# A change to a kernel

A Trainium2 kernel in raw Bass. Each change is traced through the code before it is run; then its result is given, and at the end why.

## The inputs

From the reference program:

~~~python
kernel_name = 'mk_xattn_ffn_d1_seqx_r4_f8a158'
~~~

The reference program's inputs, by name, type and shape:

~~~text
x: float32 [16, 112, 512]
ctx_2048: float32 [16, 375, 512]
mask_BxS2_bk0: bool [16, 375]
L0_ffn_gate_weight: float32 [64, 512]
L0_ffn_gate_up_proj: float32 [64, 384, 512]
L0_ffn_down_proj: float32 [64, 512, 192]
L0_ffn_similarity: float32 [64, 64]
~~~

## The kernel

This version passes the check below. Parts that the changes do not touch are left out, as marked.

~~~python
from contextlib import ExitStack
import concourse.bass as bass
from concourse import mybir
ALU = mybir.AluOpType
ACT = mybir.ActivationFunctionType
AX = mybir.AxisListType.X
F32 = mybir.dt.float32
F32R = mybir.dt.float32r
BF16 = mybir.dt.bfloat16
I32 = mybir.dt.int32
U32 = mybir.dt.uint32
U8 = mybir.dt.uint8
P = 128
B, T, D = 16, 112, 512
M, MK = 375, 3
MC = 128
MP = MK * MC
DK = D // P
E, TOPK, SELK = 64, 8, 4
THRESH = 0.5
F = 192
FR = F - P
TOK = B * T
LIST_PARTS = (2048, 16)
LIST = sum(LIST_PARTS)
FILLED = 1920
GROUPS = 5
LINE = 16
BLANKS = 128
PADS = 512
OVER = 128
PAD_LIST = E * LIST
ENTERS = T * TOPK // P
NSENT = TOPK - SELK
MAX_OVER = 128
OVER_STEPS = TOK // OVER
SIZES = [(2, 3, 128), (8, 3, 112), (7, 3, 96), (17, 2, 128), (16, 2, 112), (12, 2, 96), (1, 2, 80)]
RANKED = [(nt, m) for n, nt, m in SIZES for _ in range(n)]
STATIC = len(RANKED)
CAP_STEPS = []
# ... lines 41 to 45 left out
TILES_BEFORE = [sum(nt for nt, m in RANKED[:u]) for u in range(STATIC + 1)]
SUM_TILES = [sum(nt for nt, m in RANKED[i::2]) for i in range(2)]
WIDE = max(nt * m for nt, m in RANKED)
# ... lines 49 to 51 left out
XS, CTXS, MASKS, STORED = 6, 3, 4, 3
assert STATIC == E - 1
EPS = 1e-5
SCALE = float(D) ** -0.5
NEG = 1e30
LOW_KEY = -87.33
class At:
    def __init__(self, n):
        self.n = n
        self.par, self.turn = n % 2, n // 2
        self.four, self.turn4 = n % 4, n // 4
    def on(self, ring):
        return self.n % ring
    def nth(self, ring):
        return self.n // ring
    def __sub__(self, lag):
        return At(self.n - lag)
class Unit:
    def __init__(self, n, g=None):
        self.loop = g is not None
        self.slot = n
        self.nt, self.m = RANKED[n] if n < STATIC else (1, OVER)
        self.rows = self.nt * self.m
        self.n = n if g is None else g + n
        self.t0 = TILES_BEFORE[n] if g is None else g + TILES_BEFORE[n]
        self.tile = TILES_BEFORE[n]
    def on(self, ring):
        return self.slot % ring
    def turn(self, ring):
        return self.n // ring if not self.loop else self.n - self.slot + self.slot // ring
    def turn_of_tile(self, ring, t):
        earlier = sum(1 for v in range(self.slot) if v % ring == self.slot % ring and RANKED[v][0] > t)
        return earlier if not self.loop else self.n - self.slot + earlier
    def sums(self):
        return self.slot % 2
    def landed(self, back):
        upto = max(self.slot - back + 1, 0)
        tiles = sum(nt for v, (nt, m) in enumerate(RANKED[:upto]) if v % 2 == (self.slot - back) % 2)
        return tiles * 16
    def landed_before(self):
        tiles = sum(nt for v, (nt, m) in enumerate(RANKED[:self.slot]) if v % 2 == self.slot % 2)
        return tiles * 16 if not self.loop else (self.n - self.slot + tiles) * 16
    def units_freed(self, ring):
        return self.n if self.loop else max(self.n - ring + 1, 0)
    def tiles_freed(self, ring):
        return self.t0 if self.loop else TILES_BEFORE[max(self.n - ring + 1, 0)]
def program(nc, x, ctx, ctxT, mask, gwT, w1, w2a, w2b, sim, out):
    table = nc.dram_tensor("list_table", (PAD_LIST + BLANKS, LINE), I32, kind="Internal").ap()
    second = nc.dram_tensor("second_sum", (TOK, D), F32, kind="Internal").ap()
    normed = nc.dram_tensor("normed_tokens", (TOK, D), F32, kind="Internal").ap()
    with ExitStack() as stack:
        def sb(name, shape, dt=F32):
            return stack.enter_context(nc.sbuf_tensor(name, shape, dt))
        def two(name, shape, dt=F32):
            return [sb(f"{name}{i}", shape, dt) for i in range(2)]
        early = ExitStack()
        def sb1(name, shape, dt=F32):
            return early.enter_context(nc.sbuf_tensor(name, shape, dt))
        def two1(name, shape, dt=F32):
            return [sb1(f"{name}{i}", shape, dt) for i in range(2)]
        def rstd_tiles(name):
            return {k: early.enter_context(nc.sbuf_tensor(f"rstd_{name}_{k}", [T, 1], F32)) for k in ("var", "log", "rough", "square", "half", "exact")}
        def sem(name):
            return stack.enter_context(nc.semaphore(name))
        def sems(name, n):
            return [sem(f"{name}{i}") for i in range(n)]
        def sem2(name):
            return [sem(f"{name}{i}") for i in range(2)]
        bank = [stack.enter_context(nc.psum_tensor(f"bank{i}", [P, 512], F32)) for i in range(8)]
# ... lines 121 to 138 left out
        row = sb("row", [P, 1])
        zeros = sb("zeros", [P, D])
        blank = sb("blank", [P, BLANKS, LINE], I32)
        sim_s = sb("sim_s", [E, E])
# ... lines 143 to 211 left out
        const_pool = sem("const_pool"); const_dve = sem("const_dve"); const_in = sem("const_in")
# ... lines 213 to 216 left out
        c_norm = sem("c_norm"); c_normed = sem("c_normed"); c_renorm = sem("c_renorm"); xn_s = sem("xn_s"); xn2_s = sem("xn2_s"); madd_s = sem("madd_s"); c_score = sem("c_score"); c_resid = sem("c_resid")
        c_top = sem("c_top"); c_place = sem("c_place"); c_slots = sem("c_slots")
        xnT_ps = sem("xnT_ps"); score_ps = sem("score_ps"); pT_ps = sem("pT_ps"); read_ps = sem("read_ps")
        xn2T_ps = sem("xn2T_ps"); logit_ps = sem("logit_ps"); place_ps = sem("place_ps"); spread_ps = sem("spread_ps")
# ... lines 221 to 232 left out
        NORM, NORMED, SCORE, RESID, RENORM, TOP, PLACE, SLOTS = 1, 1, 1, 2, 1, 2, 1, 1
        def split_wait(eng, s, value):
            wait(eng, s, value)
            if not isinstance(value, int):
                eng.sem_inc(spacer, 1)
        def wait(eng, s, value):
            if not isinstance(value, int) or value > 0:
                eng.wait_ge(s, value)
        class Chain:
            count = 0
            def __init__(self, eng, s, told, n):
                self.eng, self.s, self.told, self.base, self.c = eng, s, told, n * told, 0
# ... lines 245 to 257 left out
            def done(self):
                assert self.c == self.told, (self.c, self.told)
            @staticmethod
            def start_again(eng):
                if Chain.count:
                    eng.wait_ge(linked, Chain.count)
                    eng.sem_clear(linked)
                Chain.count = 0
        def taking_turns(slot, *stages):
            going = []
            batches(slot, *((lag, lambda b, stage=stage: going.append(stage(b))) for lag, stage in stages))
            while going:
                going = [chain for chain in going if next(chain, "ended") != "ended"]
        def phase1(eng, body):
            for n in range(-3, B + 5):
                body(At(n))
        def batches(slot, *stages):
            for lag, stage in stages:
                b = slot - lag
                if 0 <= b.n < B:
                    stage(b)
        LAST = Unit(STATIC)
        def turned(u, t):
            return bank[3 + (u.tile + t) % 2][:, 0:DK * u.m].rearrange("p (c t) -> p c t", c=DK)
        def y_bank(u, t):
            return bank[5 + (u.tile + t) % 3]
        def freed_before(u, t, ring):
            return u.t0 + t if u.loop else max(u.t0 + t - ring + 1, 0)
        def stage(do, n, *args):
            if 0 <= n < STATIC:
                do(Unit(n), *args)
        def early_stage(do, n, *args):
            if 0 <= n <= STATIC:
                do(Unit(n), *args)
        def overs_of(eng):
            eng.wait_ge(c_plan, PLAN)
            return eng.value_load(prow[0:1, NOVERS:NOVERS + 1], min_val=1, max_val=MAX_OVER - 1)
        def over_loop(eng, late, early):
            overs = overs_of(eng)
            with eng.Fori(0, overs) as g:
                late(Unit(STATIC, g))
                early(Unit(STATIC, g + 1))
            return overs
        block = stack.enter_context(nc.Block())
        @block.sync
        def _(sp):
            CLEAR_AT = [B - 1, B, B + 1]
            def load_x(b):
                wait(sp, c_resid, (b.n - XS) * RESID + 1)
                sp.dma_start(xa[b.on(XS)][:], x[b.n]).then_inc(x_in[b.on(XS)], 16)
            def load_mask(b):
                wait(sp, madd_s, b.n - MASKS + 1)
                sp.dma_start(mask_s[b.on(MASKS)][:], mask[b.n:b.n + 1].broadcast_to([T, M])).then_inc(mask_in[b.on(MASKS)], 16)
            def load_ctxT(b):
                wait(sp, score_ps, b.n - CTXS + 1)
                sp.dma_start(ctxT_s[b.on(CTXS)][:], ctxT[b.n]).then_inc(ctxT_in[b.on(CTXS)], 16)
            def load_ctx(b):
                wait(sp, read_ps, b.n - CTXS + 1)
                sp.dma_start(ctx_s[b.on(CTXS)][:], ctx[b.n]).then_inc(ctx_in[b.on(CTXS)], 16)
            def store(b):
                sp.wait_ge(c_resid, b.n * RESID + 1)
                sp.dma_start(out[b.n * T:(b.n + 1) * T, :], x1[b.on(STORED)][:]).then_inc(x1_out[b.on(STORED)], 16)
            def store_normed(b):
                sp.wait_ge(xn2_s, b.n + 1)
                sp.dma_start(normed[b.n * T:(b.n + 1) * T, :], xn2[b.on(STORED)][:]).then_inc(xn2_out[b.on(STORED)], 16)
            def fill_lists(i):
                done = filled[i // (FILLED // BLANKS // GROUPS)]
                quarter = P // (PADS // BLANKS)
                source = blank[i % (PADS // BLANKS) * quarter:(i % (PADS // BLANKS) + 1) * quarter].rearrange("p n c -> p (n c)")
                per_expert = table[0:PAD_LIST].rearrange("(e n) c -> e (n c)", e=E)
                for e in range(0, E, quarter):
                    sp.dma_start(per_expert[e:e + quarter, i * BLANKS * LINE:(i + 1) * BLANKS * LINE], source).then_inc(done, 16)
            def clear_sum(i):
                sp.dma_start(second[i * P:(i + 1) * P, :], zeros[:, 0:D]).then_inc(cleared_sum, 16)
            def slot(s):
                if s.n in CLEAR_AT:
# ... lines 334 to 348 left out
            def weights_of(u):
                at = bass.ds(u.n - STATIC + 2 * E + MAX_OVER, 1) if u.loop else (
                    slice(E + u.n, E + u.n + 1) if u.n < STATIC else slice(2 * E + MAX_OVER, 2 * E + MAX_OVER + 1))
                return sp.value_load(prow[0:1, at], min_val=0, max_val=E - 1)
# ... lines 353 to 365 left out
            def load_w1(u):
                split_wait(sp, w1l_s, u.units_freed(RAW1))
                e = weights_of(u)
                for i in range(W1_PARTS):
                    part = slice(i * W1_PART, (i + 1) * W1_PART)
                    sp.dma_start(raw1[u.on(RAW1)][:, part], w1[bass.ds(e, 1), :, part].rearrange("a p f -> (a p) f")
                                 ).then_inc(w1_in[u.on(RAW1)], 16)
            def load_w2(u):
                split_wait(sp, w2l_s, u.units_freed(2))
                e = weights_of(u)
                sp.dma_start(raw2[u.on(2)][:, 0, :], w2a[bass.ds(e, 1)].rearrange("a p f -> (a p) f")).then_inc(w2_in[u.on(2)], 16)
                sp.dma_start(raw2[u.on(2)][0:FR, 1, :], w2b[bass.ds(e, 1)].rearrange("a p f -> (a p) f")).then_inc(w2_in[u.on(2)], 16)
# ... lines 378 to 393 left out
            def next_over(u):
                load_list(u)
                load_w1(u)
                load_w2(u)
# ... lines 398 to 406 left out
        def _(pool):
            nc.gpsimd.memset(ident[:], 0.0).then_inc(cleared, 1)
            pool.wait_ge(cleared, 1)
            nc.gpsimd.affine_select(out=ident[:], in_=ident[:], compare_op=ALU.not_equal, fill=1.0, base=0,
                                    pattern=[[-1, P]], channel_multiplier=1).then_inc(const_pool, 1)
            nc.gpsimd.memset(zeros[:], 0.0).then_inc(const_pool, 1)
            nc.gpsimd.memset(blank[:], 0).then_inc(cleared, 1)
            for i in range(4):
# ... lines 415 to 459 left out
            def enter(b):
                for i in range(GROUPS):
                    if b.n == i * (FILLED // GROUPS) // T:
                        pool.wait_ge(filled[i], ((FILLED // BLANKS // GROUPS) * 2 + (i == 0)) * 16)
                split_wait(pool, c_slots, (b.n + 1) * SLOTS)
                for k in range(ENTERS):
                    pool.indirect_dma_start(table, bass.IndirectOffsetOnAxis(ap=slot8[b.four][:, k:k + 1], axis=0),
                                            token[b.four][:, k, :], None).then_inc(tabled[b.four], 16)
# ... lines 468 to 474 left out
            def gather(u):
                split_wait(pool, list_in[u.on(LISTS)], (u.turn(LISTS) + 1) * 16)
                split_wait(pool, xT_ps, u.tiles_freed(XGS))
                for t in range(u.nt):
                    pool.indirect_dma_start(xg[u.on(XGS)][0:u.m, t, :], None, normed,
                                            bass.IndirectOffsetOnAxis(ap=lists[u.on(LISTS)][0:u.m, t, 0:1], axis=0),
                                            bounds_check=TOK - 1, oob_is_err=False).then_inc(gathered[u.on(XGS)][t], 16)
            def scatter(u):
                split_wait(pool, scattered[u.sums()], u.landed_before())
                for t in range(u.nt):
                    split_wait(pool, ys_s, u.t0 + t + 1)
                    pool.indirect_dma_start((out, second)[u.sums()], bass.IndirectOffsetOnAxis(ap=lists[u.on(LISTS)][0:u.m, t, 0:1], axis=0),
                                            ys[u.on(2)][0:u.m, t, :], None, compute_op=ALU.add, bounds_check=TOK - 1, oob_is_err=False
                                            ).then_inc(scattered[u.sums()], 16)
# ... lines 489 to 494 left out
            def keep_list(u):
                split_wait(pool, scattered[u.sums()], u.landed_before())
                nc.gpsimd.tensor_copy(over_list[:], lists[u.on(LISTS)][:, 0, 0:1]).then_inc(kept, 1)
                nc.gpsimd.tensor_copy(over_wt[:], lists[u.on(LISTS)][:, 0, 1:2].bitcast(F32)).then_inc(kept, 1)
            def scatter_over(u):
                split_wait(pool, kept, (u.n - STATIC + 1) * KEPT)
                split_wait(pool, ys_s, u.t0 + 1)
                pool.indirect_dma_start(second, bass.IndirectOffsetOnAxis(ap=over_list[:], axis=0),
                                        ys[u.on(2)][0:u.m, 0, :], None, compute_op=ALU.add, bounds_check=TOK - 1, oob_is_err=False
                                        ).then_inc(scattered[u.sums()], 16)
# ... lines 505 to 513 left out
        def _(dve):
            v = nc.vector
            def norm(b):
                ch = Chain(dve, c_norm, NORM, b.n)
                dve.wait_ge(x_in[b.on(XS)], (b.nth(XS) + 1) * 16)
                wait(dve, xn_s, b.n)
                yield from ch.link(v.bn_stats(st_a[:], xa[b.on(XS)][:]))
                yield from ch.link(v.bn_aggr(mv_a[:], st_a[:]))
                yield from ch.link(v.tensor_scalar(rstd_a["var"][:], mv_a[:, 1:2], EPS, None, ALU.add), tell=True)
                ch.done()
            def newton(ch, r):
                yield from ch.link(v.tensor_tensor(r["square"][:], r["rough"][:], r["rough"][:], ALU.mult))
                yield from ch.link(v.tensor_scalar(r["half"][:], r["square"][:], r["var"][:], -0.5, ALU.mult, ALU.mult))
                yield from ch.link(v.scalar_tensor_tensor(r["exact"][:], r["half"][:], 1.5, r["rough"][:], ALU.add, ALU.mult))
            def normed_x(b):
                ch = Chain(dve, c_normed, NORMED, b.n)
                dve.wait_ge(rough_a, (b.n + 1) * 2)
                yield from newton(ch, rstd_a)
                yield from ch.link(v.tensor_scalar(shift_a[:], mv_a[:, 0:1], -1.0, rstd_a["exact"][:], ALU.mult, ALU.mult), tell=True)
                ch.done()
            def norm_and_scale(b):
                yield from norm(b)
                yield from normed_x(b)
            def score(b):
                ch = Chain(dve, c_score, SCORE, b.n)
                dve.wait_ge(madd_s, b.n + 1)
                dve.wait_ge(score_ps, b.n + 1)
                wait(dve, probs_sb, b.n - 1)
                wait(dve, c_resid, (b.n - 1) * RESID)
                yield from ch.link(v.scalar_tensor_tensor(sc[b.par][:], bank[1][0:T, 0:M], SCALE, madd[b.par][:], ALU.mult, ALU.add))
                yield from ch.link(v.tensor_reduce(nmax[b.par][:], sc[b.par][:], AX, ALU.max, negate=True), tell=True)
                ch.done()
# ... lines 546 to 558 left out
            def renormed_x(b):
                ch = Chain(dve, c_renorm, RENORM, b.n)
                dve.wait_ge(rough_c, (b.n + 1) * 2)
                wait(dve, xn2_s, b.n)
                yield from newton(ch, rstd_c)
                yield from ch.link(v.tensor_scalar(shift_c[:], mv_c[:, 0:1], -1.0, rstd_c["exact"][:], ALU.mult, ALU.mult), tell=True)
                ch.done()
# ... lines 566 to 603 left out
            def publish(b):
                ch = Chain(dve, c_slots, SLOTS, b.n)
                dve.wait_ge(spread_ps, b.n + 1)
                wait(dve, tabled[b.four], b.turn4 * ENTERS * 16)
                yield from ch.link(v.tensor_scalar(slot8[b.four][:], bank[7][:, 0:ENTERS], -1.0, float(PAD_LIST), ALU.mult, ALU.add))
                yield from ch.link(v.tensor_copy(token[b.four][:, :, 1].bitcast(F32), bank[7][:, ENTERS:2 * ENTERS]))
                yield from ch.link(v.tensor_scalar(token[b.four][:, :, 0], token[b.four][:, :, 0], 4 * T, None, ALU.add), tell=True)
                ch.done()
# ... lines 612 to 635 left out
            def turns(*chains):
                going = list(chains)
                while going:
                    going = [c for c in going if next(c, "ended") != "ended"]
            def remap():
                yield from ch.link(v.tensor_scalar(prim[:], bank[0][0:E, 0:E], 0.0, None, ALU.is_gt))
                yield from ch.link(v.tensor_scalar(pen[:], prim[:], -1.0, NEG, ALU.add, ALU.mult))
                yield from ch.link(v.tensor_tensor(candm[:], sime[:], prim[:], ALU.mult))
                yield from ch.link(v.tensor_tensor(cand[:], candm[:], pen[:], ALU.add))
                yield from ch.link(v.max(best[:], cand[:]))
                yield from ch.link(v.max_index(bidx[:], best[:], cand[:]))
                yield from ch.link(v.tensor_copy(bidxf[:], bidx[:, 0:1]))
                yield from ch.link(v.scalar_tensor_tensor(repl[:], best[:, 0:1], THRESH, rep[:], ALU.is_ge, ALU.mult))
                yield from ch.link(v.tensor_tensor(diff[:], bidxf[:], row[0:E], ALU.subtract))
                yield from ch.link(v.scalar_tensor_tensor(of_expert[:, 2:3], diff[:], repl[:], row[0:E], ALU.mult, ALU.add), tell=True)
            def ranks():
                yield from ch.link(v.tensor_copy(tot[:], bank[0][0:E, 80:81]))
                yield from ch.link(v.scalar_tensor_tensor(all_keys[:], bank[0][0:E, 128:192], float(E), col[0:E, 0:E], ALU.mult, ALU.subtract))
                yield from ch.link(v.tensor_scalar(own_key[:], tot[:], float(E), row[0:E], ALU.mult, ALU.subtract))
                yield from ch.link(v.tensor_scalar(ahead[:], all_keys[:], own_key[:], None, ALU.is_gt))
                yield from ch.link(v.tensor_reduce(rank[:], ahead[:], AX, ALU.add))
                yield from ch.link(v.tensor_scalar(perm[:], col[0:E, 0:E], rank[:], None, ALU.is_equal))
            def replaceable():
                yield from ch.link(v.tensor_copy(cp[:], bank[0][0:E, 64:65]))
                yield from ch.link(v.tensor_copy(of_expert[:, 1:2], bank[0][0:E, 80:81]))
                yield from ch.link(v.tensor_tensor(sec[:], of_expert[:, 1:2], cp[:], ALU.is_gt))
                yield from ch.link(v.tensor_scalar(rep[:], cp[:], 0.0, sec[:], ALU.is_le, ALU.mult))
            def static_rows():
                yield from ch.link(v.tensor_copy(prow[:, 0:2 * E], bank[0][0:1, 256:256 + 2 * E]), tell=True)
            def overs():
                yield from ch.link(v.tensor_copy(of_rank[:], bank[0][0:E, 192:196]))
                yield from ch.link(v.tensor_scalar(over_is[:], over_thr[:], of_rank[:, 1:2], None, ALU.is_lt))
                yield from ch.link(v.tensor_reduce(nover[:], over_is[:], AX, ALU.add))
                yield from ch.link(v.tensor_scalar(nover_b[:], ones_b[0:E, 0:16], nover[:], None, ALU.mult), tell=True)
            def over_rows():
                yield from ch.link(v.tensor_copy(cum[:], bank[0][0:E, 208:209]))
                yield from ch.link(v.tensor_tensor(before_[:], cum[:], nover[:], ALU.subtract))
                yield from ch.link(v.scalar_tensor_tensor(entry[:], of_rank[:, 0:1], float(LIST), cap[:], ALU.mult, ALU.add))
                yield from ch.link(v.tensor_scalar(begun[:], col[0:E, :], before_[:], None, ALU.is_ge))
                yield from ch.link(v.scalar_tensor_tensor(owns[:], col[0:E, :], cum[:], begun[:], ALU.is_lt, ALU.mult))
                yield from ch.link(v.scalar_tensor_tensor(first[:], before_[:], -float(OVER), entry[:], ALU.mult, ALU.add))
                yield from ch.link(v.tensor_scalar(of_rank[:, 3:4], first[:], -float(PAD_LIST), None, ALU.add), tell=True)
            def over_row_values():
                yield from ch.link(v.tensor_scalar(prow[:, NOVERS:NOVERS + 1], bank[0][0:1, 224:225], 1.0, None, ALU.max))
                yield from ch.link(v.tensor_tensor(over_at[:], plan_row[0:1, 384:512], over_row[:], ALU.mult))
                yield from ch.link(v.scalar_tensor_tensor(prow[:, 2 * E:2 * E + MAX_OVER], plan_row[0:1, 0:MAX_OVER], float(PAD_LIST),
                                                          over_at[:], ALU.add, ALU.add))
                yield from ch.link(v.tensor_copy(prow[:, 2 * E + MAX_OVER:2 * E + 2 * MAX_OVER],
                                                 plan_row[0:1, MAX_OVER:2 * MAX_OVER]), tell=True)
            def slot(s):
                Chain.start_again(dve)
                if s.n == TOTALS_AT + 1:
                    dve.wait_ge(plan_ps, 1)
                    turns(place_entries(s - 4), replaceable(), ranks(), remap())
                else:
                    taking_turns(s, (4, place_entries), (3, top), (-1, norm_and_scale), (2, renormed_x))
                taking_turns(s, (0, score))
                if s.n == 0:
                    constants()
                taking_turns(s, (1, resid))
                taking_turns(s, (4, publish))
# ... lines 697 to 705 left out
            def h_gate(u):
                W = u.rows
                dve.wait_ge(silu_s, u.n * 2 + 1)
                dve.wait_ge(gu_ps, u.n * 3 + 2)
                wait(dve, hh_s, u.n)
                wait(dve, hl_s, u.n)
                v.tensor_tensor(h[:, 0, 0:W], sg[:, 0, 0:W], bank[1][:, 0:W], ALU.mult).then_inc(h_s, 1)
            def h_rest(u):
                W = u.rows
                dve.wait_ge(silu_s, u.n * 2 + 2)
                dve.wait_ge(gu_ps, u.n * 3 + 3)
                v.tensor_tensor(h[0:FR, 1, 0:W], sg[0:FR, 1, 0:W], bank[2][FR:P, 0:W], ALU.mult).then_inc(h_s, 1)
                v.tensor_tensor(h[FR:P, 1, 0:W], sg[0:FR, 1, 0:W], bank[2][FR:P, 0:W], ALU.mult).then_inc(h_s, 1)
            def h_low(u):
                W = u.rows
                dve.wait_ge(h_s, u.n * 3 + 3)
                dve.wait_ge(hh_s, u.n + 1)
                wait(dve, y_ps, u.tiles_freed(2))
                v.tensor_tensor(hl[u.on(2)][:, :, 0:W], h[:, :, 0:W], hh[u.on(2)][:, :, 0:W].bitcast(F32),
                                ALU.subtract).then_inc(hl_s, 1)
            def x_low(u, ts):
                wait(dve, gu_ps, u.units_freed(2) * 3)
                for t in ts:
                    if t < u.nt:
                        dve.wait_ge(xh_s, u.t0 + t + 1)
                        part = slice(t * u.m, (t + 1) * u.m)
                        v.tensor_tensor(xl[u.on(2)][:, :, part], turned(u, t),
                                        xh[u.on(2)][:, :, part].bitcast(F32), ALU.subtract).then_inc(xl_s, 1)
            def w1_low(u):
                dve.wait_ge(w1h_s, u.n + 1)
                wait(dve, gu_ps, u.units_freed(2) * 3)
                v.tensor_tensor(w1l[u.on(2)][:].rearrange("p c f -> p (c f)"), raw1[u.on(RAW1)][:],
                                w1h[u.on(2)][:].rearrange("p c f -> p (c f)").bitcast(F32), ALU.subtract).then_inc(w1l_s, 1)
            def w2_low(u):
                dve.wait_ge(w2h_s, u.n + 1)
                wait(dve, y_ps, u.tiles_freed(2))
                b = u.on(2)
                v.tensor_tensor(w2l[b][:], raw2[b][:, 0, :], w2h[b][:, 0, :].bitcast(F32), ALU.subtract)
                v.tensor_tensor(w2h[b][FR:P, 1, :], raw2[b][0:FR, 1, :], w2h[b][0:FR, 1, :].bitcast(F32),
                                ALU.subtract).then_inc(w2l_s, 1)
            w1_low(Unit(0))
            x_low(Unit(0), (0, 1, 2))
            for r in range(STATIC):
                early_stage(x_low, r + 1, (0, 1))
                early_stage(w1_low, r + 1)
                stage(h_gate, r)
                early_stage(x_low, r + 1, (2,))
                stage(w2_low, r)
                stage(h_rest, r)
                stage(h_low, r)
            def late(u):
                h_gate(u)
                w2_low(u)
                h_rest(u)
                h_low(u)
            def next_over(u):
                x_low(u, (0,))
                w1_low(u)
            over_loop(dve, late, next_over)
        @block.scalar
        def _(act):
            a = nc.scalar
            def copy_pT(b):
                act.wait_ge(pT_ps, b.n + 1)
                wait(act, read_ps, b.n - 1)
                a.copy(pT[b.par][:], bank[2][0:MC, 0:MK * T].rearrange("p (c t) -> p c t", c=MK)).then_inc(pT_sb, 1)
            def copy_xn2T(b):
                act.wait_ge(xn2T_ps, b.n + 1)
                wait(act, logit_ps, b.n - 1)
                a.copy(xn2T[b.par][:], bank[4][:, 0:DK * T].rearrange("p (c t) -> p c t", c=DK)).then_inc(xn2T_sb, 1)
            def exps(b):
                act.wait_ge(c_top, b.n * TOP + 1)
                wait(act, c_place, (b.n - 1) * PLACE)
                a.activation(eall[b.par][:], key[b.par][:, 0:E], ACT.Exp, accum_out=esum[b.par][:]).then_inc(exps_sb, 1)
            def mask_add(b):
                act.wait_ge(mask_in[b.on(MASKS)], (b.nth(MASKS) + 1) * 16)
                wait(act, c_score, (b.n - 1) * SCORE)
                a.activation(madd[b.par][:], mask_s[b.on(MASKS)][:], ACT.Copy, scale=NEG, bias=-NEG).then_inc(madd_s, 1)
            def norm_x(b):
                act.wait_ge(c_normed, (b.n + 1) * NORMED)
                wait(act, xnT_ps, b.n - 1)
                a.activation(xn[b.par][:], xa[b.on(XS)][:], ACT.Identity, bias=shift_a[:], scale=rstd_a["exact"][:]).then_inc(xn_s, 1)
            def norm_x1(b):
                act.wait_ge(c_renorm, (b.n + 1) * RENORM)
                wait(act, xn2T_ps, b.n - STORED + 1)
                wait(act, xn2_out[b.on(STORED)], b.nth(STORED) * 16)
                a.activation(xn2[b.on(STORED)][:], x1[b.on(STORED)][:], ACT.Identity, bias=shift_c[:], scale=rstd_c["exact"][:]).then_inc(xn2_s, 1)
            def exp_scores(b):
                act.wait_ge(c_score, (b.n + 1) * SCORE)
                wait(act, c_resid, (b.n - 1) * RESID)
                wait(act, pT_ps, b.n - 1)
                a.activation(pr[b.par][:, 0:M], sc[b.par][:], ACT.Exp, bias=nmax[b.par][:],
                             accum_out=rsum[b.par][:]).then_inc(probs_sb, 1)
            def copy_xnT(b):
                act.wait_ge(xnT_ps, b.n + 1)
                wait(act, score_ps, b.n - 1)
                a.copy(xnT[b.par][:], bank[0][:, 0:DK * T].rearrange("p (c t) -> p c t", c=DK)).then_inc(xnT_sb, 1)
            def rough(s, c, links, r):
                def stage(b):
                    act.wait_ge(c, (b.n + 1) * links)
                    a.activation(r["log"][:], r["var"][:], ACT.Ln).then_inc(s, 1)
                    act.wait_ge(s, b.n * 2 + 1)
                    a.activation(r["rough"][:], r["log"][:], ACT.Exp, scale=-0.5).then_inc(s, 1)
                return stage
            nc.scalar.preload_act_table_set("natural_log_exp_and_others")
            phase1(act, lambda s: batches(s, (1, copy_pT), (-1, rough(rough_a, c_norm, NORM, rstd_a)), (2, norm_x1),
                                          (3, exps), (-1, norm_x), (2, copy_xn2T), (0, exp_scores), (-1, copy_xnT),
                                          (-1, mask_add), (1, rough(rough_c, c_resid, RESID, rstd_c))))
            nc.scalar.preload_act_table(ACT.Silu)
            def silu_gate(u):
                W = u.rows
                act.wait_ge(gu_ps, u.n * 3 + 1)
                wait(act, h_s, u.n * 3)
                a.activation(sg[:, 0, 0:W], bank[0][:, 0:W], ACT.Silu).then_inc(silu_s, 1)
            def silu_rest(u):
                W = u.rows
                act.wait_ge(gu_ps, u.n * 3 + 3)
                a.activation(sg[0:FR, 1, 0:W], bank[2][0:FR, 0:W], ACT.Silu).then_inc(silu_s, 1)
            def h_high(u):
                W = u.rows
                act.wait_ge(h_s, u.n * 3 + 3)
                wait(act, y_ps, u.tiles_freed(2))
                a.copy(hh[u.on(2)][:, :, 0:W], h[:, :, 0:W]).then_inc(hh_s, 1)
            def y_out(u):
                if u.loop:
                    split_wait(act, kept, (u.n - STATIC + 1) * KEPT)
                wait(act, scattered[u.sums()], u.landed_before() if u.loop else u.landed(2))
                for t in range(u.nt):
                    act.wait_ge(y_ps, u.t0 + t + 1)
                    of_row = over_wt[:] if u.loop else lists[u.on(LISTS)][0:u.m, t, 1:2].bitcast(F32)
                    a.activation(ys[u.on(2)][0:u.m, t, :], y_bank(u, t)[0:u.m, :], ACT.Copy, scale=of_row).then_inc(ys_s, 1)
            def x_high(u, ts):
                wait(act, gu_ps, u.units_freed(2) * 3)
                for t in ts:
                    if t < u.nt:
                        act.wait_ge(xT_ps, u.t0 + t + 1)
                        a.copy(xh[u.on(2)][:, :, t * u.m:(t + 1) * u.m], turned(u, t)).then_inc(xh_s, 1)
            def w1_high(u):
                act.wait_ge(w1_in[u.on(RAW1)], (u.turn(RAW1) + 1) * 16 * W1_PARTS)
                wait(act, gu_ps, u.units_freed(2) * 3)
                a.copy(w1h[u.on(2)][:].rearrange("p c f -> p (c f)"), raw1[u.on(RAW1)][:]).then_inc(w1h_s, 1)
            def w2_high(u):
                act.wait_ge(w2_in[u.on(2)], (u.turn(2) + 1) * 32)
                wait(act, y_ps, u.tiles_freed(2))
                b = u.on(2)
                a.copy(w2h[b][:, 0, :], raw2[b][:, 0, :])
                a.copy(w2h[b][0:FR, 1, :], raw2[b][0:FR, 1, :]).then_inc(w2h_s, 1)
            w1_high(Unit(0))
            x_high(Unit(0), (0, 1, 2))
            for r in range(STATIC):
                early_stage(x_high, r + 1, (0, 1))
                early_stage(w1_high, r + 1)
                stage(silu_gate, r)
                early_stage(x_high, r + 1, (2,))
                stage(w2_high, r)
                stage(silu_rest, r)
                stage(h_high, r)
                stage(y_out, r - 1)
            y_out(Unit(STATIC - 1))
            def late(u):
                silu_gate(u)
                w2_high(u)
                silu_rest(u)
                h_high(u)
                y_out(u)
            def next_over(u):
                x_high(u, (0,))
                w1_high(u)
            over_loop(act, late, next_over)
        @block.tensor
        def _(pe):
            pe.wait_ge(const_pool, 1)
            def turn_probs(b):
                pe.wait_ge(probs_sb, b.n + 1)
                wait(pe, pT_sb, b.n)
                for c in range(MK):
                    mm = pe.transpose(bank[2][0:MC, c * T:(c + 1) * T], pr[b.par][:, c * MC:(c + 1) * MC], ident[0:T, 0:T])
                mm.then_inc(pT_ps, 1)
            def turn_xn2(b):
                pe.wait_ge(xn2_s, b.n + 1)
                wait(pe, xn2T_sb, b.n)
                for c in range(DK):
                    mm = pe.transpose(bank[4][:, c * T:(c + 1) * T], xn2[b.on(STORED)][:, c * P:(c + 1) * P], ident[0:T, 0:T])
                mm.then_inc(xn2T_ps, 1)
            def scores(b):
                pe.wait_ge(ctxT_in[b.on(CTXS)], (b.nth(CTXS) + 1) * 16)
                pe.wait_ge(xnT_sb, b.n + 1)
                wait(pe, c_score, b.n * SCORE)
                for c in range(DK):
                    mm = pe.matmul(bank[1][0:T, 0:M], xnT[b.par][:, c, :], ctxT_s[b.on(CTXS)][:, c, 0:M],
                                   start=(c == 0), stop=(c == DK - 1))
                mm.then_inc(score_ps, 1)
            def readout(b):
                pe.wait_ge(ctx_in[b.on(CTXS)], (b.nth(CTXS) + 1) * 16)
                pe.wait_ge(pT_sb, b.n + 1)
                wait(pe, c_resid, b.n * RESID)
                for c in range(MK):
                    mm = pe.matmul(bank[3][0:T, :], pT[b.par][:, c, :], ctx_s[b.on(CTXS)][:, c, :],
                                   start=(c == 0), stop=(c == MK - 1))
                mm.then_inc(read_ps, 1)
            def logits(b):
                pe.wait_ge(xn2T_sb, b.n + 1)
                wait(pe, c_top, b.n * TOP)
                for c in range(DK):
                    mm = pe.matmul(bank[5][0:T, 0:E], xn2T[b.par][:, c, :], gw_s[:, c, :],
                                   start=(c == 0), stop=(c == DK - 1))
                mm.then_inc(logit_ps, 1)
            def places(b):
                pe.wait_ge(c_top, (b.n + 1) * TOP)
                wait(pe, c_place, b.n * PLACE)
                pe.matmul(bank[6][0:T, 0:E], ones_b[0:2, 0:T], list_base[:], start=True, stop=False)
                pe.matmul(bank[6][0:T, 0:E], tri[:], mk[b.par][:, 1, :], start=False, stop=False)
                mm = pe.matmul(bank[6][0:T, 0:E], minus[:], run[b.par][:, 1, :], start=False, stop=True)
                mm.then_inc(place_ps, 1)
            def spread(b):
                pe.wait_ge(c_place, (b.n + 1) * PLACE)
                wait(pe, c_slots, b.n * SLOTS)
                both = bank[7][:, 0:2 * ENTERS].rearrange("p (v k) -> p v k", v=2)
                pe.matmul(both, ident[0:T, :], entry8[:, :, 0:ENTERS], start=True, stop=False)
                pe.matmul(both, spread_to[:], last8[:], start=False, stop=True).then_inc(spread_ps, 1)
            def turn_xn(b):
                pe.wait_ge(xn_s, b.n + 1)
                wait(pe, xnT_sb, b.n)
                for c in range(DK):
                    mm = pe.transpose(bank[0][:, c * T:(c + 1) * T], xn[b.par][:, c * P:(c + 1) * P], ident[0:T, 0:T])
                mm.then_inc(xnT_ps, 1)
            def totals():
                pe.wait_ge(c_top, B * TOP)
                pe.matmul(bank[0][0:E, 0:E], ones_b[0:T, 0:E], run[0][:, 0, :], start=True, stop=True)
                pe.matmul(bank[0][0:E, 64:80], run[0][:, 0, :], ones_b[0:T, 0:16], start=True, stop=True)
                pe.matmul(bank[0][0:E, 80:96], run[0][:, 1, :], ones_b[0:T, 0:16], start=True, stop=True)
                pe.matmul(bank[0][0:E, 128:192], ones_b[0:T, 0:E], run[0][:, 1, :], start=True, stop=True).then_inc(plan_ps, 1)
            def slot(s):
                if s.n == 1:
                    pe.wait_ge(const_pool, CONSTS)
                if s.n == 2:
                    pe.wait_ge(const_in, 32)
                    pe.wait_ge(const_dve, DVE_CONSTS)
                batches(s, (1, turn_probs), (0, scores), (1, readout), (2, turn_xn2), (-1, turn_xn), (2, logits), (3, places))
                if s.n == TOTALS_AT:
                    totals()
                batches(s, (4, spread))
            phase1(pe, slot)
            pe.wait_ge(c_plan, 1)
            pe.matmul(bank[0][0:1, 256:256 + E], of_expert[:, 0:1], perm[:], start=True, stop=True)
            pe.matmul(bank[0][0:1, 256 + E:256 + 2 * E], of_expert[:, 2:3], perm[:], start=True, stop=True)
            pe.matmul(bank[0][0:E, 192:196], perm[:], of_expert[:], start=True, stop=True).then_inc(plan_ps, 1)
            pe.wait_ge(c_plan, 3)
            pe.matmul(bank[0][0:E, 208:224], tri_incl[:], nover_b[:], start=True, stop=True)
            pe.matmul(bank[0][0:1, 224:240], nover_b[:, 0:1], ones_b[0:E, 0:16], start=True, stop=True).then_inc(plan_ps, 1)
            pe.wait_ge(c_plan, 4)
            pe.matmul(bank[1][0:1, 0:128], of_rank[:, 3:4], owns[:], start=True, stop=True)
            pe.matmul(bank[1][0:1, 128:256], of_rank[:, 2:3], owns[:], start=True, stop=True)
            pe.matmul(bank[1][0:1, 384:512], ones_f[:], owns[:], start=True, stop=True).then_inc(plan_ps, 1)
            pe.wait_ge(c_plan, PLAN)
            def turn_rows(u, ts):
                for t in ts:
                    if t < u.nt:
                        pe.wait_ge(gathered[u.on(XGS)][t], (u.turn_of_tile(XGS, t) + 1) * 16)
                        wait(pe, xl_s, freed_before(u, t, 2))
                        for c in range(DK):
                            mm = pe.transpose(turned(u, t)[:, c, :], xg[u.on(XGS)][0:u.m, t, c * P:(c + 1) * P],
                                              ident[0:u.m, 0:u.m])
                        mm.then_inc(xT_ps, 1)
            def gate_up(u, m):
                W = u.rows
                b = u.on(2)
                pe.wait_ge(w1l_s, u.n + 1)
                pe.wait_ge(xl_s, u.t0 + u.nt)
                if m == 0:
                    wait(pe, silu_s, u.n * 2)
                else:
                    wait(pe, h_s, u.n * 3)
                for c in range(DK):
                    wh, wl = w1h[b][:, c, m * P:(m + 1) * P], w1l[b][:, c, m * P:(m + 1) * P]
                    mh, ml = xh[b][:, c, 0:W], xl[b][:, c, 0:W]
                    pe.matmul(bank[m][:, 0:W], wh, mh, start=(c == 0), stop=False)
                    pe.matmul(bank[m][:, 0:W], wh, ml, start=False, stop=False)
                    mm = pe.matmul(bank[m][:, 0:W], wl, mh, start=False, stop=(c == DK - 1))
                mm.then_inc(gu_ps, 1)
            def down(u):
                b = u.on(2)
                pe.wait_ge(hl_s, u.n + 1)
                pe.wait_ge(w2l_s, u.n + 1)
                for t in range(u.nt):
                    wait(pe, ys_s, freed_before(u, t, 3))
                    s = slice(t * u.m, (t + 1) * u.m)
                    o = y_bank(u, t)[0:u.m, :]
                    pe.matmul(o, hh[b][:, 0, s], w2h[b][:, 0, :], start=True, stop=False)
                    pe.matmul(o, hh[b][:, 0, s], w2l[b][:], start=False, stop=False)
                    pe.matmul(o, hl[b][:, 0, s], w2h[b][:, 0, :], start=False, stop=False)
                    pe.matmul(o, hh[b][:, 1, s], w2h[b][:, 1, :], start=False, stop=False)
                    pe.matmul(o, hl[b][:, 1, s], w2h[b][:, 1, :], start=False, stop=True).then_inc(y_ps, 1)
            turn_rows(Unit(0), (0, 1, 2))
            for r in range(STATIC):
                early_stage(turn_rows, r + 1, (0, 1))
                stage(gate_up, r, 0)
                early_stage(turn_rows, r + 1, (2,))
                stage(gate_up, r, 1)
                stage(gate_up, r, 2)
                stage(down, r - 1)
            down(Unit(STATIC - 1))
            def late(u):
                for m in range(3):
                    gate_up(u, m)
                down(u)
            over_loop(pe, late, lambda u: turn_rows(u, (0,)))
DVE_CONSTS = 13 + len(CAP_STEPS)
CONSTS = 19 + PADS // BLANKS + XGS + 3 * NSENT
NOVERS = 2 * E + 2 * MAX_OVER
KEPT = 2
PLAN_STATIC, PLAN = 2, 5
TOTALS_AT = B + 2
def kernel(x, ctx_2048, mask_BxS2_bk0, L0_ffn_gate_weight, L0_ffn_gate_up_proj, L0_ffn_down_proj, L0_ffn_similarity):
    import numpy as np
    import concourse.bacc as bacc
    from concourse.bass_utils import run_bass_kernel_spmd
    ctx = np.pad(np.asarray(ctx_2048), ((0, 0), (0, MP - M), (0, 0)))
    ctxT = ctx.transpose(0, 2, 1).reshape(B, DK, P, MP).transpose(0, 2, 1, 3)
    ctx = ctx.reshape(B, MK, MC, D).transpose(0, 2, 1, 3)
    gwT = np.asarray(L0_ffn_gate_weight).T.reshape(DK, P, E).transpose(1, 0, 2)
    gu = np.asarray(L0_ffn_gate_up_proj)
    gate, up = gu[:, :F], gu[:, F:]
    w1 = np.concatenate([gate[:, :P], up[:, :P], gate[:, P:], up[:, P:]], axis=1)
    w1 = w1.transpose(0, 2, 1).reshape(E, DK, P, 2 * F).transpose(0, 2, 1, 3).reshape(E, P, DK * 2 * F)
    w2 = np.asarray(L0_ffn_down_proj).transpose(0, 2, 1)
    data = {
        "in_x": np.asarray(x), "in_ctx": ctx, "in_ctxT": ctxT,
        "in_mask": np.asarray(mask_BxS2_bk0), "in_gwT": gwT, "in_w1": w1,
        "in_w2a": w2[:, :P], "in_w2b": w2[:, P:], "in_sim": np.asarray(L0_ffn_similarity),
    }
    data = {k: np.ascontiguousarray(a) for k, a in data.items()}
    nc = bacc.Bacc("TRN2", target_bir_lowering=False, num_devices=1)
    args = [nc.dram_tensor(k, a.shape, mybir.dt.from_np(a.dtype), kind="ExternalInput").ap() for k, a in data.items()]
    args.append(nc.dram_tensor("out_rows", (TOK, D), F32, kind="ExternalOutput").ap())
    program(nc, *args)
    rows = run_bass_kernel_spmd(nc, [data], core_ids=[0]).results[0]["out_rows"]
    return rows[:TOK].reshape(B, T, D)
~~~

## The check

Each version is built for the chip and then run in the instruction-level simulator with its race detector on. The run must end, and the outputs must be finite and agree with the reference within bounds. A version can fail by a data race, a semaphore race, a deadlock, NaN or inf, wrong values, a read of memory that it has not written, or a refusal by the build. The simulator fills memory that was never written with NaN and refuses most reads of bytes that still belong to an earlier tile.

## Change 1, to the kernel above

~~~diff
--- before.py
+++ after.py
@@ -929,6 +929,7 @@
                 for c in range(DK):
                     mm = pe.transpose(bank[0][:, c * T:(c + 1) * T], xn[b.par][:, c * P:(c + 1) * P], ident[0:T, 0:T])
                 mm.then_inc(xnT_ps, 1)
+            WARM, WARM_LAST = 3, 24
             def totals():
                 pe.wait_ge(c_top, B * TOP)
                 pe.matmul(bank[0][0:E, 0:E], ones_b[0:T, 0:E], run[0][:, 0, :], start=True, stop=True)
@@ -944,6 +945,8 @@
                 batches(s, (1, turn_probs), (0, scores), (1, readout), (2, turn_xn2), (-1, turn_xn), (2, logits), (3, places))
                 if s.n == TOTALS_AT:
                     totals()
+                for i in range(WARM):
+                    pe.matmul(bank[6][:, 128:384], zeros[:, 0:P], zeros[:, 0:256], start=True, stop=True)
                 batches(s, (4, spread))
             phase1(pe, slot)
             pe.wait_ge(c_plan, 1)
@@ -958,6 +961,8 @@
             pe.matmul(bank[1][0:1, 128:256], of_rank[:, 2:3], owns[:], start=True, stop=True)
             pe.matmul(bank[1][0:1, 384:512], ones_f[:], owns[:], start=True, stop=True).then_inc(plan_ps, 1)
             pe.wait_ge(c_plan, PLAN)
+            for i in range(WARM_LAST):
+                pe.matmul(bank[0][:, 0:256], zeros[:, 0:P], zeros[:, 0:256], start=True, stop=True)
             def turn_rows(u, ts):
                 for t in ts:
                     if t < u.nt:
~~~

### Trace

1. The hunks.
 - Hunk 1 adds `WARM, WARM_LAST = 3, 24`, plain Python constants.
 - Hunk 2 adds, in each PE phase 1 slot, three matmuls into `bank[6][:, 128:384]`. Both operands come from `zeros`; there is no wait and no increment.
 - Hunk 3 adds 24 matmuls into `bank[0][:, 0:256]` from `zeros`, after `pe.wait_ge(c_plan, PLAN)`.

2. Hunk 1. The names are bound inside the tensor function, before `phase1(pe, slot)` calls `slot`. No printed line uses them otherwise. Closed.

3. Operand legality. `zeros` is F32 `[P, D]` = `[128, 512]`. The stationary slice is `[128,128]`, the moving slice `[128,256]`, and the output `[128,256]` fp32. Columns 128 to 383 are bytes 512 to 1535, inside one 2 KiB bank. The output is PSUM. The sizes are legal for TensorE.

4. Who writes `zeros` before the first read? Pool runs `memset(ident)` with an increment on `cleared`. It then waits on `cleared`, runs `affine_select(... ident ...).then_inc(const_pool, 1)`, and then `nc.gpsimd.memset(zeros[:], 0.0).then_inc(const_pool, 1)`. So in the printed Pool order, `const_pool` = 1 means ident is finished and `const_pool` = 2 means `zeros` is finished.

5. What has PE waited for by its first read? It begins with `pe.wait_ge(const_pool, 1)`. `phase1` starts at s = -3. There the lags (1, 0, 1, 2, -1, 2, 3) give b = -4, -3, -4, -5, -2, -5, -6, and `if 0 <= b.n < B` drops every one. The two `if s.n ==` tests are false and so is `TOTALS_AT` = 18. The first effective instruction after the ident wait is therefore a warm matmul reading `zeros[:, 0:P]` and `zeros[:, 0:256]`.

6. Does a later wait cover it? `pe.wait_ge(const_pool, CONSTS)` stands under `if s.n == 1`, so slots -3 to 0 precede it. Slot -2 has b = -1 for `turn_xn`, also dropped. Slot -1 runs `turn_xn(0)` behind `xn_s`, a chain through DVE and ACT that no printed line ties to the `zeros` memset. Thus at least the six matmuls of slots -3 and -2 need only `const_pool >= 1`. Once the ident increment lands, the Pool memset of 512 fp32 per partition and the PE read run with nothing between them. This is an unordered write and read of SBUF. A read that comes before the memset would also meet bytes never written, but the missing order holds on every schedule.

7. Does the bank 6 output disturb `places`? That group writes `bank[6][0:T, 0:E]`, columns 0 to 63, disjoint from 128 to 383. The warm `start=True` clears written-bits over the whole bank. However, the `places` group opens with `start=True` and ends with `stop=True` before the warm matmuls, all on PE, and the Trainium skill states that matmuls complete in program order. No sum is cut. Values close.

8. Is the bank free of other engines? At s = 5, `places(2)` waits `c_place >= 2` and then increments `place_ps` to 3. The warm matmuls follow at once. DVE consumes the places in `place_entries(2)`, in its slot 6 by `(4, place_entries)`. The body of `place_entries` is left out, so its exact read is not shown. By the printed handshake (`place_ps` forward, `c_place` back), the warm matmuls have no wait on `c_place`. The next such wait is `places(3)` in slot 6. The Trainium skill's PSUM page says that TensorE writing and VectorE reading the same bank × quadrant at once collide even on disjoint columns. This is a second suspected pair, on partitions 0 to 111; the read itself is in the left-out body.

9. Slots at the end. In s = 19 and 20, `places` is past its last b = 15, yet warm matmuls still write bank 6. Phase 2 uses bank 6 through `y_bank`, written by `down` with `start=True` later on PE. No stale value remains there.

10. Hunk 3. By `c_plan >= 5`, the `over_row_values` read of `bank[0][0:1, 224:225]` has been told. The earlier plan reads feed that chain, and `copy_xnT` ended in phase 1. The next PE user is `gate_up(Unit(0), 0)` with `start=True` into `bank[0]`, and ACT's `silu_gate` waits on `gu_ps >= 1`, posted after it. `zeros` is long written by then, since slot 1's `CONSTS` wait has passed. Closed.

11. Weighing. No cyclic wait arises, because the additions neither wait nor increment. The warm product in bank 6 has no printed reader, so wrong outputs are not the main outcome. The `zeros` read in slot -3 against the Pool memset is certain and is met first; the bank 6 collision comes later. The forecast is a data race, with a read of unwritten bytes as the nearest alternative.

Verdict before the run: it fails with a data race (chance of passing: 4 in 100).

### Result

The version failed with a data race.

~~~text
RaceCondition: Single-core race (core 0)
READ(zeros) without proper synchronization with prior op WRITE(zeros) which is Pool instruction #8, but this READ is only synchronized with Pool instructions through #7.
Prior Instruction I-4376 :  PL Memset out=[dt.float32@zeros_set:[[512, 128], [1, 512]]] mode=Const constant=0  update:S[const_pool]++1
Current Instruction I-11819 :  PE Matmult wait:S[const_pool]>=1 out=[dt.float32@bank6_set+128:[[512, 128], [1, 256]]] in=[dt.float32@zeros_set:[[512, 128], [1, 256]], dt.float32@zeros_set:[[512, 128], [1, 128]]] start_tensor_calc=True stop_tensor_calc=True tile_size=(128, 128) tile_position=(0, 0) 
~~~

## Trying a fix

Step 6 found this. The message's `const_pool>=1` covers Pool through #7, while the `zeros` memset is #8. This repair waits for 2 at PE's start. The same missing order in step 8 likely concerns bank 6, so warm matmuls move behind `places`' `c_place` guard.

~~~diff
--- before.py
+++ after.py
@@ -875,5 +875,5 @@
         @block.tensor
         def _(pe):
-            pe.wait_ge(const_pool, 1)
+            pe.wait_ge(const_pool, 2)
             def turn_probs(b):
                 pe.wait_ge(probs_sb, b.n + 1)
@@ -943,9 +943,11 @@
                     pe.wait_ge(const_in, 32)
                     pe.wait_ge(const_dve, DVE_CONSTS)
-                batches(s, (1, turn_probs), (0, scores), (1, readout), (2, turn_xn2), (-1, turn_xn), (2, logits), (3, places))
+                batches(s, (1, turn_probs), (0, scores), (1, readout), (2, turn_xn2), (-1, turn_xn), (2, logits))
+                wait(pe, c_place, min(s.n - 3, B) * PLACE)
+                for i in range(WARM):
+                    pe.matmul(bank[6][:, 128:384], zeros[:, 0:P], zeros[:, 0:256], start=True, stop=True)
+                batches(s, (3, places))
                 if s.n == TOTALS_AT:
                     totals()
-                for i in range(WARM):
-                    pe.matmul(bank[6][:, 128:384], zeros[:, 0:P], zeros[:, 0:256], start=True, stop=True)
                 batches(s, (4, spread))
             phase1(pe, slot)
~~~

Count 2 includes the `zeros` memset, the second printed `const_pool` increment. The moved wait asks for no more than `places` asks in slots 4 to 18, and in slot 19 no more than `spread(15)`, so it should close no cycle. `places` still opens its own group afterwards. The remaining risk is a left-out reader of bank 6, or a `c_place` increment that precedes the last read of it; both look unlikely. Chance of passing: 90 in 100.

The patched version passed the check.

The run confirms the `zeros` order; the version was not run on a chip. Count 2 cures the fault. It also holds the transposes until `zeros` is filled, as any wait ahead of the first warm matmul would, since by step 5 no other PE instruction that does work comes before that matmul. The bank 6 move, untested alone, guesses at the left-out `place_entries` and gives up overlap of the warm matmuls with that work.

## Why change 1 failed

The deciding rule, from the code and the message: a wait on one engine's increment does not cover that engine's later instructions. In the kernel before the change no printed PE line reads `zeros`, so a wait that covered ident alone sufficed for the transposes ahead of slot 1's `CONSTS` wait.

On a chip the two accesses are also unordered, but the product lands in bank 6 columns 128 to 383, which no printed line reads before `down` overwrites them with `start=True`. By the printed code, this pair alone would not change the output.

The trace in hindsight. Step 6 decided it, using step 4's reading of the Pool order and step 5's empty slots. Recounted: 2 slots times 3 is 6 matmuls behind the ident wait alone, B + 2 = 18, and the seven dropped indices of slot -3 all agree.

One sentence of step 8 is false: the next wait on `c_place` after slot 5's warm matmuls is that of `spread(1)` in the same slot, not that of `places(3)`. It asks only for 2, which `places(2)` has already waited for, so it orders nothing new.

Step 8's bank 6 collision rested on the left-out `place_entries`. The first run stopped on `zeros`, and no run tested that pair alone. In the patched version the warm matmuls stay in bank 6 but follow a wait on `c_place` for the earlier places and precede the new `places` group, so its pass does not show whether the collision was real. Step 10's remark that earlier plan reads feed the chain also rested partly on left-out lines; the 24 matmuls stay in the patched version, so the simulator accepted them there.

To carry over. When filler instructions are added to an engine's early loop slots, count which producer increment the engine's waits have reached by the first trip, and check that it includes the one that writes the filler's operand.
